# A change to a kernel

A Trainium2 kernel in raw Bass. Each change is traced through the code before it is run; then its result is given, and at the end why.

## The kernel

This version passes the check below. Parts that the changes do not touch are left out, as marked.

~~~python
import concourse.bass as bass
from concourse import mybir
from contextlib import ExitStack
def gnn_program(nc, x, src, dst, edge_attr, mlp_w, mlp_b, ew1, ew2, bn_g, bn_b, out):
    f32, f16, i32 = mybir.dt.float32, mybir.dt.float16, mybir.dt.int32
    ALU, ACT, AX = mybir.AluOpType, mybir.ActivationFunctionType, mybir.AxisListType
    P = 128
    N, D = x.shape
    E = src.shape[0]
    K_ATTR = edge_attr.shape[1]
    L = mlp_w.shape[0]
    HALVES = D // P
    BLOCKS = -(-N // P)
    TAIL = N - (BLOCKS - 1) * P
    LO, HI = 64, 49
    NP = LO * HI
    WIN = 16
    NW = NP // WIN
    WQ = LO // WIN
    WKEYS = BLOCKS * WIN
    WT = 3
    CAP = WT * P
    UN = 4
    CH = 448
    NCH = NP // CH
    LAST_CH = N - (NCH - 1) * CH
    EPP = 420
    EP = P * EPP
    ROWS = E // EPP
    REST = E - ROWS * EPP
    PAD_DST = 4000
    GRP = 2
    HALF = EP // GRP
    LC = 480
    LSTEPS = HALF // LC
    HCH = 70
    HSTEPS = EPP // HCH
    TW = 8
    DSCALE = 1024.0
    HSCALE = 256.0
    EPS = 1e-5
    BQ = 5
    NBQ = BLOCKS // BQ
    assert NP >= N and NP % CH == 0 and EP >= E + CAP and BLOCKS * P >= N and D == 2 * P
    assert HALF % LC == 0 and LSTEPS % 8 == 0 and EPP % HCH == 0 and HSTEPS % 2 == 0 and NW % UN == 0
    assert BLOCKS % BQ == 0 and TAIL <= LO
    ctx = ExitStack()
    with ctx:
        ctx.enter_context(nc.allow_non_contiguous_dma(reason="short tables, once"))
        def sb(name, shape, dt):
            return ctx.enter_context(nc.sbuf_tensor(name, shape, dt))
        def sem(name):
            return ctx.enter_context(nc.semaphore(name))
        edge_table = nc.dram_tensor("edge_table", [EP, TW], f32).ap()
        src_lo_dram = nc.dram_tensor("src_lo_dram", [EP], f16).ap()
        src_hi_dram = nc.dram_tensor("src_hi_dram", [EP], f16).ap()
        src_factor_dram = nc.dram_tensor("src_factor_dram", [EP], f32).ap()
        dst_factor_dram = nc.dram_tensor("dst_factor_dram", [NP], f32).ap()
        starts_dram = nc.dram_tensor("starts_dram", [NW], i32).ap()
        countsT = sb("countsT", [P, BLOCKS * NP], f16)
        hT = sb("hT", [P, HALVES * NP], f32)
# ... lines 62 to 66 left out
        iota_row = sb("iota_row", [P, CH], f16)
        zeros16 = sb("zeros16", [P, CH], f16)
        ident = sb("ident", [P, P], f32)
        win_node = sb("win_node", [P, NW], f32)
        win_key = sb("win_key", [P, NW], f32)
        starts_row = sb("starts_row", [1, NW], i32)
        flag_row = sb("flag_row", [1, 1], i32)
        edge_buf = sb("edge_buf", [P, UN, WT, TW], f32)
# ... lines 75 to 80 left out
        mv_a = sb("mv_a", [P, 2 * BLOCKS], f32)
        def early(lo, n, dt=f16):
            view = countsT[:, lo:lo + n]
            return view if dt == f16 else view.bitcast(dt)
        lo_bc = early(0, HALF)
        hi_bc = early(HALF, HALF)
        at = GRP * HALF
        oh_lo = early(at, 2 * HCH * LO).rearrange("p (b t v) -> p b t v", b=2, v=LO)
        oh_hi = early(at + 2 * HCH * LO, 2 * HCH * HI).rearrange("p (b t v) -> p b t v", b=2, v=HI)
        factor_rows = early(at, 2 * 2 * 4 * LC, f32).rearrange("p (b n) -> p b n", b=2)
        picked = early(at + 16 * LC, 2 * 2 * LC, f32).rearrange("p (b n) -> p b n", b=2)
        table_at = at + 2 * HCH * (LO + HI)
        table_tile = early(table_at, 2 * EPP * TW, f32).rearrange("p (e w) -> p e w", w=TW)
        assert 20 * LC <= 2 * HCH * (LO + HI) and table_at + 2 * EPP * TW <= BLOCKS * NP
        hs_f = hs[:, :].bitcast(f32)
        src_f = hs_f[:, 0:EPP]
        dst_f = hs_f[:, EPP:2 * EPP]
        src_i = hs_f[:, 2 * EPP:3 * EPP].bitcast(i32)
        dst_i = hs_f[:, 3 * EPP:4 * EPP].bitcast(i32)
        tmp_i = hs_f[:, 4 * EPP:5 * EPP].bitcast(i32)
        next_i = hs_f[:, 5 * EPP:6 * EPP].bitcast(i32)
# ... lines 102 to 105 left out
        attr = hT[:, 0:EPP * K_ATTR].rearrange("p (e k) -> p e k", k=K_ATTR)
        q = EPP * K_ATTR
        src_factor = hT[:, q:q + EPP]
        src_lo = hT[:, q + EPP:q + EPP + EPP // 2].bitcast(f16)
        src_hi = hT[:, q + EPP + EPP // 2:q + 2 * EPP].bitcast(f16)
        dst_lo = hT[:, q + 2 * EPP:q + 2 * EPP + EPP // 2].bitcast(f16)
        dst_hi = hT[:, q + 2 * EPP + EPP // 2:q + 3 * EPP].bitcast(f16)
        disorder = hT[:, q + 3 * EPP:q + 4 * EPP]
        q2 = q + 4 * EPP
# ... lines 115 to 121 left out
        group_of = hT[:, q2 + 512:q2 + 514]
        lanes = hT[:, q2 + 514:q2 + 515]
        lane_lo = hT[:, q2 + 515:q2 + 516]
        lane_hi = hT[:, q2 + 516:q2 + 517]
# ... lines 126 to 133 left out
        assert q2 + 600 + P <= HALVES * NP
        attr_sums = hT[0:K_ATTR, 0:NP]
        attr_parts = hT[0:K_ATTR, NP:2 * NP].bitcast(f16).rearrange("p (s n) -> p s n", s=2)
        work16 = work[:, :].bitcast(f16)
        oh_key = work16[:, 0:2 * WT * WKEYS].rearrange("p (b k v) -> p b k v", b=2, k=WT)
        o = 2 * WT * WKEYS
        oh_src = work16[:, o:o + 2 * WT * P].rearrange("p (b k v) -> p b k v", b=2, k=WT)
        o += 2 * WT * P
        oh_dst = work16[:, o:o + 2 * WT * WIN].rearrange("p (b k v) -> p b k v", b=2, k=WT)
        weights = work[:, 0:4 * D].rearrange("p (k n) -> p k n", k=4)
        agg = work[:, 4 * D:4 * D + 2 * CH].rearrange("p (f n) -> p f n", f=HALVES)
        dst_factor = work[:, 4 * D + 2 * CH:4 * D + 3 * CH]
        banks = [ctx.enter_context(nc.psum_tensor(f"bank{n}", [P, 512], f32)) for n in range(8)]
        s_pads, s_src, s_dst, s_next, s_attr = (sem(n) for n in ("s_pads", "s_src", "s_dst", "s_next", "s_attr"))
        s_iota, s_ident0, s_ident = sem("s_iota"), sem("s_ident0"), sem("s_ident")
        s_dve1, s_codes, s_codes_out, s_bc = sem("s_dve1"), sem("s_codes"), sem("s_codes_out"), sem("s_bc")
        s_hist_oh, s_hist_mm, s_hist, s_deg, s_rep = (sem(n) for n in ("s_hist_oh", "s_hist_mm", "s_hist", "s_deg", "s_rep"))
        s_clamped, s_sqrt, s_dblk = sem("s_clamped"), sem("s_sqrt"), sem("s_dblk")
        s_starts, s_starts_out, s_starts_in = sem("s_starts"), sem("s_starts_out"), sem("s_starts_in")
        s_bad, s_badsum = sem("s_bad"), sem("s_badsum")
        s_rowf, s_rowf_out = sem("s_rowf"), sem("s_rowf_out")
        s_match, s_look, s_picked, s_reduced, s_rows = (sem(n) for n in ("s_match", "s_look", "s_picked", "s_reduced", "s_rows"))
        s_rows_out = [sem("s_rows_out0"), sem("s_rows_out1")]
        s_factor, s_table, s_table_out, s_z = sem("s_factor"), sem("s_table"), sem("s_table_out"), sem("s_z")
        def edges_in(eng, tile, flat, count, signal):
            full, rest = count // EPP, count % EPP
            eng.dma_start(tile[0:full], flat[0:full * EPP].rearrange("(p e) -> p e", e=EPP)).then_inc(signal, 16)
            eng.dma_start(tile[full:full + 1, 0:rest], flat[full * EPP:count].unsqueeze(0)).then_inc(signal, 16)
        with nc.Block() as block:
            @block.gpsimd
            def _(pool):
                nc.gpsimd.memset(dst_i, PAD_DST)
                nc.gpsimd.memset(src_i, 0)
                nc.gpsimd.memset(next_i, PAD_DST)
                nc.gpsimd.memset(attr, 0.0).then_inc(s_pads, 1)
                nc.gpsimd.iota(iota_row[:, :], [[1, CH]], base=0, channel_multiplier=0,
                               allow_small_or_imprecise_dtypes=True)
                nc.gpsimd.iota(lanes, [[0, 1]], base=0, channel_multiplier=1, allow_small_or_imprecise_dtypes=True)
                nc.gpsimd.iota(steps5, [[WIN, 5]], base=0, channel_multiplier=0, allow_small_or_imprecise_dtypes=True)
                nc.gpsimd.iota(win_node[:, :], [[WIN, NW]], base=0, channel_multiplier=0,
                               allow_small_or_imprecise_dtypes=True)
                nc.gpsimd.iota(win_key[:, :], [[WKEYS, NW]], base=0, channel_multiplier=0,
                               allow_small_or_imprecise_dtypes=True).then_inc(s_iota, 1)
                nc.gpsimd.memset(zeros16[:, :], 0.0)
                nc.gpsimd.memset(ident[:, :], 0.0).then_inc(s_ident0, 1)
                pool.wait_ge(s_ident0, 1)
                nc.gpsimd.affine_select(out=ident[:, :], in_=ident[:, :], compare_op=ALU.not_equal, fill=1.0,
                                        base=0, pattern=[[-1, P]], channel_multiplier=1).then_inc(s_ident, 1)
            @block.sync
            def _(sp):
                sp.wait_ge(s_pads, 1)
                edges_in(sp, dst_i, dst, E, s_dst)
                edges_in(sp, src_i, src, E, s_src)
                edges_in(sp, next_i, dst[1:E], E - 1, s_next)
                sp.dma_start(attr[0:ROWS], edge_attr[0:ROWS * EPP, :].rearrange("(p e) k -> p e k", e=EPP)
                             ).then_inc(s_attr, 16)
                sp.dma_start(attr[ROWS:ROWS + 1, 0:REST], edge_attr[ROWS * EPP:E, :].unsqueeze(0)).then_inc(s_attr, 16)
                sp.wait_ge(s_codes, 1)
                sp.dma_start(src_lo_dram.rearrange("(p e) -> p e", e=EPP), src_lo).then_inc(s_codes_out, 16)
                sp.dma_start(src_hi_dram.rearrange("(p e) -> p e", e=EPP), src_hi).then_inc(s_codes_out, 16)
                sp.wait_ge(s_codes_out, 32)
                for g in range(GRP):
                    sp.dma_start(lo_bc[g * LO:(g + 1) * LO],
                                 src_lo_dram[g * HALF:(g + 1) * HALF].partition_broadcast(LO)).then_inc(s_bc, 16)
                    sp.dma_start(hi_bc[g * HI:(g + 1) * HI],
                                 src_hi_dram[g * HALF:(g + 1) * HALF].partition_broadcast(HI)).then_inc(s_bc, 16)
                sp.wait_ge(s_starts, 1)
                sp.dma_start(starts_dram.rearrange("(h q) -> q h", q=WQ), starts_i[0:WQ]).then_inc(s_starts_out, 16)
                sp.wait_ge(s_rowf, 1)
                sp.dma_start(dst_factor_dram.rearrange("(h l) -> l h", l=LO), t3[0:LO]).then_inc(s_rowf_out, 16)
                sp.wait_ge(s_starts_out, 16)
                sp.dma_start(starts_row[:, :], starts_dram.unsqueeze(0)).then_inc(s_starts_in, 16)
                with sp.Fori(0, LSTEPS // 8) as k:
                    for b in range(2):
                        sp.wait_ge(s_rows, k * 8 + 4 * b + 4)
                        sp.dma_start(src_factor_dram.rearrange("(g s n) -> g s n", g=GRP, n=4 * LC)
                                     [:, bass.ds(2 * k + b, 1), :].rearrange("g s n -> g (s n)"),
                                     factor_rows[0:GRP, b, :]).then_inc(s_rows_out[b], 16)
                for b in range(2):
                    sp.wait_ge(s_rows_out[b], 16 * (LSTEPS // 8))
                sp.dma_start(src_factor, src_factor_dram.rearrange("(p e) -> p e", e=EPP)).then_inc(s_factor, 16)
                sp.wait_ge(s_table, 1)
                sp.dma_start(edge_table.rearrange("(p e) w -> p (e w)", e=EPP),
                             table_tile.rearrange("p e w -> p (e w)")).then_inc(s_table_out, 16)
                sp.wait_ge(s_starts_in, 16)
                sp.wait_ge(s_rowf_out, 16)
                sp.wait_ge(s_table_out, 16)
            @block.vector
            def _(dve):
                steps = [0]
                def link(ins):
                    steps[0] += 1
                    ins.then_inc(s_dve1, 1)
                    dve.wait_ge(s_dve1, steps[0])
                dve.wait_ge(s_pads, 1)
                dve.wait_ge(s_iota, 1)
                link(nc.vector.memset(table_tile, 0.0))
                dve.wait_ge(s_dst, 32)
                link(nc.vector.tensor_copy(dst_f, dst_i))
                link(nc.vector.tensor_scalar(tmp_i, dst_i, LO - 1, None, ALU.bitwise_and))
                link(nc.vector.tensor_copy(dst_lo, tmp_i))
                link(nc.vector.tensor_scalar(tmp_i, dst_i, 6, None, ALU.logical_shift_right))
                link(nc.vector.tensor_copy(dst_hi, tmp_i))
                def hist(t0, b):
                    nc.vector.tensor_tensor(
                        oh_lo[:, b], iota_row[:, 0:LO].unsqueeze(1).broadcast_to([P, HCH, LO]),
                        dst_lo[:, bass.ds(t0, HCH)].unsqueeze(2).broadcast_to([P, HCH, LO]), ALU.is_equal)
                    nc.vector.tensor_tensor(
                        oh_hi[:, b], iota_row[:, 0:HI].unsqueeze(1).broadcast_to([P, HCH, HI]),
                        dst_hi[:, bass.ds(t0, HCH)].unsqueeze(2).broadcast_to([P, HCH, HI]), ALU.is_equal
                    ).then_inc(s_hist_oh, 1)
                for b in range(2):
                    hist(b * HCH, b)
                with dve.Fori(1, HSTEPS // 2) as k:
                    for b in range(2):
                        dve.wait_ge(s_hist_mm, 2 * k + b - 1)
                        hist((2 * k + b) * HCH, b)
                dve.wait_ge(s_src, 32)
                link(nc.vector.tensor_copy(src_f, src_i))
                link(nc.vector.tensor_scalar(tmp_i, src_i, LO - 1, None, ALU.bitwise_and))
                link(nc.vector.tensor_copy(src_lo, tmp_i))
                link(nc.vector.tensor_scalar(tmp_i, src_i, 6, None, ALU.logical_shift_right))
                nc.vector.tensor_copy(src_hi, tmp_i).then_inc(s_codes, 1)
                dve.wait_ge(s_codes, 1)
                link(nc.vector.tensor_scalar(tmp_i, src_i, P - 1, None, ALU.bitwise_and))
                link(nc.vector.tensor_copy(table_tile[:, :, 1], tmp_i))
                link(nc.vector.tensor_scalar(tmp_i, src_i, 7, None, ALU.logical_shift_right))
                link(nc.vector.scalar_tensor_tensor(table_tile[:, :, 0], dst_f, float(BLOCKS), tmp_i, ALU.mult, ALU.add))
                link(nc.vector.tensor_copy(table_tile[:, :, 2], dst_f))
                dve.wait_ge(s_next, 32)
                link(nc.vector.tensor_tensor(disorder, dst_i, next_i, ALU.is_gt))
                link(nc.vector.reduce_sum(bad, disorder, AX.X))
# ... lines 266 to 312 left out
                nc.vector.tensor_copy(flag_row[:, :], banks[5][0:1, 0:1])
                dve.wait_ge(s_bc, 16 * 2 * GRP)
                with dve.Fori(0, 7) as k:
                    part = lo_bc[:, bass.ds(k * (HALF // 7), HALF // 7)]
                    nc.vector.tensor_scalar(part, part, lane_lo, None, ALU.is_equal).then_inc(s_match, 1)
                with dve.Fori(0, LSTEPS // 8) as k:
                    for j in range(8):
                        n = k * 8 + j
                        dve.wait_ge(s_look, n + 1)
                        dve.wait_ge(s_reduced, n + 1)
                        nc.vector.scalar_tensor_tensor(
                            picked[0:GRP * HI, j % 2], hi_bc[0:GRP * HI, bass.ds(n * LC, LC)], lane_hi[0:GRP * HI],
                            banks[j % 2][0:GRP * HI, 0:LC], ALU.is_equal, ALU.mult).then_inc(s_picked, 1)
                dve.wait_ge(s_attr, 32)
                dve.wait_ge(s_factor, 16)
                link(nc.vector.tensor_tensor(attr, attr, src_factor.unsqueeze(2).broadcast_to([P, EPP, K_ATTR]), ALU.mult))
                link(nc.vector.tensor_copy(attr16[:, :, 0:K_ATTR], attr))
                link(nc.vector.tensor_tensor(attr16[:, :, K_ATTR:2 * K_ATTR], attr, attr16[:, :, 0:K_ATTR], ALU.subtract))
                nc.vector.tensor_copy(table_tile[:, :, 4:8], attr16.bitcast(f32)).then_inc(s_table, 1)
            @block.scalar
            def _(act):
                act.wait_ge(s_clamped, 1)
                nc.scalar.activation(t2, t1, ACT.Sqrt).then_inc(s_sqrt, 1)
                def rows(k, first):
                    for j in range(8):
                        if j % 4 == 0 and not first:
                            act.wait_ge(s_rows_out[j // 4], k * 16)
                        act.wait_ge(s_reduced, k * 8 + j + 3)
                        nc.scalar.copy(factor_rows[0:GRP, j // 4, (j % 4) * LC:(j % 4 + 1) * LC],
                                       banks[2 + j % 2][0:GRP, 0:LC]).then_inc(s_rows, 1)
                rows(0, True)
                with act.Fori(1, LSTEPS // 8) as k:
                    rows(k, False)
            @block.tensor
            def _(pe):
                pe.wait_ge(s_ident, 1)
                nc.tensor.matmul(banks[0][0:LO, 0:HI], zeros16[:, 0:LO], zeros16[:, 0:HI], start=True, stop=False)
                with pe.Fori(0, HSTEPS // 2) as k:
                    for b in range(2):
                        pe.wait_ge(s_hist_oh, 2 * k + b + 1)
                        for t in range(HCH):
                            last = nc.tensor.matmul(banks[0][0:LO, 0:HI], oh_lo[:, b, t, :], oh_hi[:, b, t, :],
                                                    start=False, stop=False)
                        last.then_inc(s_hist_mm, 1)
                nc.tensor.matmul(banks[0][0:LO, 0:HI], zeros16[:, 0:LO], zeros16[:, 0:HI], start=False,
                                 stop=True).then_inc(s_hist, 1)
                pe.wait_ge(s_deg, 1)
                nc.tensor.matmul(banks[1][:, 0:HI], twice[0:LO, :], t3[0:LO], start=True, stop=True)
                nc.tensor.matmul(banks[2][0:WQ, 0:HI], below[0:LO, 4:5].broadcast_to([LO, WQ]), t3[0:LO], start=True, stop=True)
                nc.tensor.matmul(banks[3][0:WQ, 0:HI], below[0:LO, 0:WQ], t3[0:LO], start=True, stop=True)
                nc.tensor.matmul(banks[4][0:WQ, 0:HI], within[0:LO], t3[0:LO], start=True, stop=True).then_inc(s_rep, 1)
                pe.wait_ge(s_bad, 1)
                nc.tensor.matmul(banks[5][0:1, 0:1], bad, ones1, start=True, stop=True).then_inc(s_badsum, 1)
                pe.wait_ge(s_dblk, 1)
                pe.wait_ge(s_match, 7)
                pe.sem_inc(s_reduced, 2)
                def look(n, j):
                    if j >= 2:
                        pe.wait_ge(s_picked, n - 1)
                    for s in range(2):
                        last = nc.tensor.matmul(banks[j % 2][0:GRP * HI, 0:LC], dblk[:, s, 0:GRP * HI],
                                                lo_bc[:, bass.ds(n * LC, LC)], start=(s == 0), stop=(s == 1))
                    last.then_inc(s_look, 1)
                with pe.Fori(0, LSTEPS // 8) as k:
                    look(k * 8, 0)
                    for j in range(8):
                        if j < 7:
                            look(k * 8 + j + 1, j + 1)
                        pe.wait_ge(s_picked, k * 8 + j + 1)
                        if j >= 2:
                            pe.wait_ge(s_rows, k * 8 + j - 1)
                        nc.tensor.matmul(banks[2 + j % 2][0:GRP, 0:LC], group_of[0:GRP * HI], picked[0:GRP * HI, j % 2],
                                         start=True, stop=True).then_inc(s_reduced, 1)
                    pe.wait_ge(s_rows, k * 8 + 8)
        s_edges = [sem(f"s_edges{j}") for j in range(UN)]
        s_onehots, s_window, s_taken = sem("s_onehots"), sem("s_window"), sem("s_taken")
        s_all_oh, s_all_mm, s_all_block, s_all_taken = (sem(n) for n in ("s_all_oh", "s_all_mm", "s_all_block", "s_all_taken"))
        s_sums, s_part, s_parts_in = sem("s_sums"), sem("s_part"), sem("s_parts_in")
        with nc.Block() as block:
            @block.sync
            def _(sp):
                irregular = sp.value_load(flag_row[0:1, 0:1])
                with sp.If(irregular > 0):
                    sp.nop()
                with sp.Else():
                    def fetch(k, first):
                        for j in range(UN):
                            w = UN * k + j
                            start = sp.value_load(starts_row[0:1, bass.ds(w, 1)], min_val=0, max_val=E)
                            if not first:
                                sp.wait_ge(s_window, w - UN + 1)
                            sp.dma_start(edge_buf[:, j].rearrange("p k w -> p (k w)"),
                                         edge_table[bass.ds(start, CAP), :].rearrange("(p k) w -> p (k w)", k=WT)
                                         ).then_inc(s_edges[j], 16)
                    fetch(0, True)
                    with sp.Fori(1, NW // UN) as k:
                        fetch(k, False)
                sp.wait_ge(s_part, 2)
                for s in range(2):
                    r = LO + K_ATTR * s
                    sp.dma_start(counts3[r:r + K_ATTR, BLOCKS - 1, :], attr_parts[:, s, :]).then_inc(s_parts_in, 16)
                sp.wait_ge(s_parts_in, 32)
            @block.vector
            def _(dve):
                irregular = dve.value_load(flag_row[0:1, 0:1])
                with dve.If(irregular > 0):
                    def all_edges(first, t, node0):
                        dve.wait_ge(s_all_mm, first)
                        for c in range(NCH):
                            last = nc.vector.tensor_scalar(all_dst[:, c * CH:(c + 1) * CH], iota_row[:, :], float(c * CH),
                                                           dst_f[:, bass.ds(t, 1)], ALU.add, ALU.is_equal)
                        if node0 is not None:
                            last = nc.vector.tensor_scalar(all_src, iota_row[:, 0:P], node0,
                                                           src_f[:, bass.ds(t, 1)], ALU.add, ALU.is_equal)
                        last.then_inc(s_all_oh, 1)
                    with dve.Fori(0, BLOCKS) as a:
                        with dve.Fori(0, EPP) as t:
                            all_edges(a * EPP + t + 1, t, win_node[:, bass.ds(a * (P // WIN), 1)])
                    with dve.Fori(0, EPP) as t:
                        all_edges(BLOCKS * EPP + t + 1, t, None)
                with dve.Else():
                    def onehots(k, first):
                        for j in range(UN):
                            w = UN * k + j
                            b = j % 2
                            dve.wait_ge(s_edges[j], 16 * k + 16)
                            if not (first and j < 2):
                                dve.wait_ge(s_window, w - 1)
                            for t in range(WT):
                                nc.vector.tensor_scalar(oh_key[:, b, t, :], iota_row[:, 0:WKEYS], win_key[:, bass.ds(w, 1)],
                                                        edge_buf[:, j, t, 0:1], ALU.add, ALU.is_equal)
                                nc.vector.tensor_scalar(oh_src[:, b, t, :], iota_row[:, 0:P], edge_buf[:, j, t, 1:2],
                                                        None, ALU.is_equal)
                                last = nc.vector.tensor_scalar(oh_dst[:, b, t, :], iota_row[:, 0:WIN],
                                                               win_node[:, bass.ds(w, 1)], edge_buf[:, j, t, 2:3],
                                                               ALU.add, ALU.is_equal)
                            last.then_inc(s_onehots, 1)
                    onehots(0, True)
                    with dve.Fori(1, NW // UN) as k:
                        onehots(k, False)
                dve.wait_ge(s_sums, 1)
                nc.vector.tensor_copy(attr_parts[:, 0, :], attr_sums).then_inc(s_part, 1)
                dve.wait_ge(s_part, 1)
                nc.vector.tensor_tensor(attr_parts[:, 1, :], attr_sums, attr_parts[:, 0, :], ALU.subtract).then_inc(s_part, 1)
            @block.tensor
            def _(pe):
                irregular = pe.value_load(flag_row[0:1, 0:1])
                with pe.If(irregular > 0):
                    def all_edges(base, lhsT, rows):
                        for c in range(NCH):
                            nc.tensor.matmul(banks[c][0:rows, 0:CH], zeros16[:, 0:rows], zeros16[:, :], start=True, stop=False)
                        with pe.Fori(0, EPP) as t:
                            pe.wait_ge(s_all_oh, base + t + 1)
                            parts = lhsT(t)
                            for w in parts:
                                for c in range(NCH):
                                    last = nc.tensor.matmul(banks[c][0:rows, 0:CH], w, all_dst[:, c * CH:(c + 1) * CH],
                                                            start=False, stop=False)
                            last.then_inc(s_all_mm, 1)
                        for c in range(NCH):
                            last = nc.tensor.matmul(banks[c][0:rows, 0:CH], zeros16[:, 0:rows], zeros16[:, :], start=False, stop=True)
                        last.then_inc(s_all_block, 1)
# ... lines 475 to 479 left out
                    all_edges(BLOCKS * EPP, lambda t: [attr16[:, bass.ds(t, 1), K_ATTR * s:K_ATTR * (s + 1)]
                                                       .rearrange("p o k -> p (o k)") for s in range(2)], K_ATTR)
                with pe.Else():
                    def products(k, first):
                        for j in range(UN):
                            w = UN * k + j
                            b = j % 2
                            pe.wait_ge(s_onehots, w + 1)
                            if not (first and j < 2):
                                pe.wait_ge(s_taken, w - 1)
                            for t in range(WT):
                                nc.tensor.matmul(banks[b][:, 0:WKEYS], oh_src[:, b, t, :], oh_key[:, b, t, :],
                                                 start=(t == 0), stop=(t == WT - 1))
                            for t in range(WT):
                                a16 = edge_buf[:, j, t, 4:8].bitcast(f16)
                                for s in range(2):
                                    last = nc.tensor.matmul(banks[2 + b][0:K_ATTR, 0:WIN], a16[:, K_ATTR * s:K_ATTR * (s + 1)],
                                                            oh_dst[:, b, t, :], start=(t == 0 and s == 0),
                                                            stop=(t == WT - 1 and s == 1))
                            last.then_inc(s_window, 1)
                    products(0, True)
                    with pe.Fori(1, NW // UN) as k:
                        products(k, False)
            @block.scalar
            def _(act):
                irregular = act.value_load(flag_row[0:1, 0:1])
                with act.If(irregular > 0):
# ... lines 507 to 541 left out
        EWR = slice(LO, LO + 2 * K_ATTR)
        x_again = countsT[:, 0:2 * BLOCKS * D].bitcast(f32).rearrange("p (i f) -> p i f", i=BLOCKS)
        out_tiles = countsT[:, 2 * BLOCKS * D:4 * BLOCKS * D].bitcast(f32).rearrange("p (i f) -> p i f", i=BLOCKS)
        def nodes(i):
            return P if i < BLOCKS - 1 else TAIL
        with nc.Block() as block:
# ... lines 548 to 580 left out
            def _(pool):
                nc.gpsimd.memset(ewt[:, :], 0.0).then_inc(s_ewparts, 1)
            @block.vector
            def _(dve):
                steps = [0]
                def link(ins):
                    steps[0] += 1
                    ins.then_inc(s_chain, 1)
                    dve.wait_ge(s_chain, steps[0])
# ... lines 590 to 621 left out
                CHAIN = 11
# ... lines 623 to 777 left out
_INS = ["x", "src", "dst", "edge_attr_4", "L0_gnn_mlp_w", "L0_gnn_mlp_b", "L0_gnn_ew1", "L0_gnn_ew2", "L0_gnn_bn_g", "L0_gnn_bn_b"]
def kernel(**inputs):
# ... lines 780 to 785 left out
    for name in _INS:
        a = _np.ascontiguousarray(inputs[name])
        arrays[f"in_{name}"] = a
        args.append(nc.dram_tensor(f"in_{name}", a.shape, _mybir.dt.from_np(a.dtype), kind="ExternalInput").ap())
    shape = inputs["x"].shape
    args.append(nc.dram_tensor("out_0", shape, _mybir.dt.float32, kind="ExternalOutput").ap())
# ... lines 792 to 795 left out
~~~

## The check

Each version is built for the chip and then run in the instruction-level simulator with its race detector on. The run must end, and the outputs must be finite and agree with the reference within bounds. A version can fail by a data race, a semaphore race, a deadlock, NaN or inf, wrong values, a read of memory that it has not written, or a refusal by the build. The simulator fills memory that was never written with NaN and refuses most reads of bytes that still belong to an earlier tile.

## Change 1, to the kernel above

~~~diff
--- before.py
+++ after.py
@@ -31,9 +31,11 @@
     PAD_DST = 4000
     GRP = 2
     HALF = EP // GRP
-    LC = 480
-    LSTEPS = HALF // LC
-    HCH = 70
+    LT = 6
+    LC = LO * LT
+    LUN = 10
+    LSTEPS = EPP // LT
+    HCH = 42
     HSTEPS = EPP // HCH
     TW = 8
     DSCALE = 1024.0
@@ -42,7 +44,7 @@
     BQ = 5
     NBQ = BLOCKS // BQ
     assert NP >= N and NP % CH == 0 and EP >= E + CAP and BLOCKS * P >= N and D == 2 * P
-    assert HALF % LC == 0 and LSTEPS % 8 == 0 and EPP % HCH == 0 and HSTEPS % 2 == 0 and NW % UN == 0
+    assert HALF == LO * EPP and LSTEPS % LUN == 0 and LT % 2 == 0 and EPP % HCH == 0 and HSTEPS % 2 == 0 and NW % UN == 0 and NW // UN % 2 == 1
     assert BLOCKS % BQ == 0 and TAIL <= LO
     ctx = ExitStack()
     with ctx:
@@ -54,7 +56,6 @@
         edge_table = nc.dram_tensor("edge_table", [EP, TW], f32).ap()
         src_lo_dram = nc.dram_tensor("src_lo_dram", [EP], f16).ap()
         src_hi_dram = nc.dram_tensor("src_hi_dram", [EP], f16).ap()
-        src_factor_dram = nc.dram_tensor("src_factor_dram", [EP], f32).ap()
         dst_factor_dram = nc.dram_tensor("dst_factor_dram", [NP], f32).ap()
         starts_dram = nc.dram_tensor("starts_dram", [NW], i32).ap()
         countsT = sb("countsT", [P, BLOCKS * NP], f16)
@@ -85,13 +86,15 @@
         lo_bc = early(0, HALF)
         hi_bc = early(HALF, HALF)
         at = GRP * HALF
-        oh_lo = early(at, 2 * HCH * LO).rearrange("p (b t v) -> p b t v", b=2, v=LO)
-        oh_hi = early(at + 2 * HCH * LO, 2 * HCH * HI).rearrange("p (b t v) -> p b t v", b=2, v=HI)
-        factor_rows = early(at, 2 * 2 * 4 * LC, f32).rearrange("p (b n) -> p b n", b=2)
-        picked = early(at + 16 * LC, 2 * 2 * LC, f32).rearrange("p (b n) -> p b n", b=2)
-        table_at = at + 2 * HCH * (LO + HI)
+        oh_lo = early(at, 2 * HCH * LO).rearrange("p (b v t) -> p b v t", b=2, v=LO)
+        oh_hi = early(at + 2 * HCH * LO, 2 * HCH * HI).rearrange("p (b v t) -> p b v t", b=2, v=HI)
+        digit_of = early(at + 2 * HCH * (LO + HI), HCH * LO).rearrange("p (v t) -> p v t", v=LO)
+        picked = early(at, 2 * 2 * LC, f32).rearrange("p (b t v) -> p b t v", b=2, v=LO)
+        table_at = at + 2 * HCH * (LO + HI) + HCH * LO
         table_tile = early(table_at, 2 * EPP * TW, f32).rearrange("p (e w) -> p e w", w=TW)
-        assert 20 * LC <= 2 * HCH * (LO + HI) and table_at + 2 * EPP * TW <= BLOCKS * NP
+        assert 4 * LC <= 2 * HCH * (LO + HI) and table_at + 2 * EPP * TW <= BLOCKS * NP
+        lo_bc3 = lo_bc.rearrange("p (q t) -> p q t", t=EPP)
+        hi_bc3 = hi_bc.rearrange("p (q t) -> p q t", t=EPP)
         hs_f = hs[:, :].bitcast(f32)
         src_f = hs_f[:, 0:EPP]
         dst_f = hs_f[:, EPP:2 * EPP]
@@ -134,12 +137,22 @@
         assert q2 + 600 + P <= HALVES * NP
         attr_sums = hT[0:K_ATTR, 0:NP]
         attr_parts = hT[0:K_ATTR, NP:2 * NP].bitcast(f16).rearrange("p (s n) -> p s n", s=2)
+        TILES = UN * WT
+        wide = hT[:, NP:2 * NP].bitcast(f16)
+        oh_src = wide[:, 0:2 * TILES * P].rearrange("p (b v n) -> p b v n", b=2, v=P)
+        o = 2 * TILES * P
+        oh_dst = wide[:, o:o + 2 * TILES * WIN].rearrange("p (b n v) -> p b n v", b=2, n=TILES)
+        o += 2 * TILES * WIN
+        lane16 = wide[:, o:o + 2 * TILES].rearrange("p (b n) -> p b n", b=2)
+        o += 2 * TILES
+        own_key = wide[:, o:o + 4 * TILES].bitcast(f32).rearrange("p (b n) -> p b n", b=2)
+        o += 4 * TILES
+        assert NP + o // 2 <= 2 * NP - (TILES * P + TILES * WIN) // 2
+        lane_of = wide[:, 2 * NP - TILES * P:2 * NP].rearrange("p (v n) -> p v n", v=P)
+        node_of = wide[:, 2 * NP - TILES * P - TILES * WIN:2 * NP - TILES * P]
+        assert q2 + 600 + P <= 2 * NP - (TILES * P + TILES * WIN) // 2
         work16 = work[:, :].bitcast(f16)
-        oh_key = work16[:, 0:2 * WT * WKEYS].rearrange("p (b k v) -> p b k v", b=2, k=WT)
-        o = 2 * WT * WKEYS
-        oh_src = work16[:, o:o + 2 * WT * P].rearrange("p (b k v) -> p b k v", b=2, k=WT)
-        o += 2 * WT * P
-        oh_dst = work16[:, o:o + 2 * WT * WIN].rearrange("p (b k v) -> p b k v", b=2, k=WT)
+        oh_key = work16[:, 0:UN * WT * WKEYS].rearrange("p (b k v) -> p b k v", b=UN, k=WT)
         weights = work[:, 0:4 * D].rearrange("p (k n) -> p k n", k=4)
         agg = work[:, 4 * D:4 * D + 2 * CH].rearrange("p (f n) -> p f n", f=HALVES)
         dst_factor = work[:, 4 * D + 2 * CH:4 * D + 3 * CH]
@@ -152,9 +165,8 @@
         s_starts, s_starts_out, s_starts_in = sem("s_starts"), sem("s_starts_out"), sem("s_starts_in")
         s_bad, s_badsum = sem("s_bad"), sem("s_badsum")
         s_rowf, s_rowf_out = sem("s_rowf"), sem("s_rowf_out")
-        s_match, s_look, s_picked, s_reduced, s_rows = (sem(n) for n in ("s_match", "s_look", "s_picked", "s_reduced", "s_rows"))
-        s_rows_out = [sem("s_rows_out0"), sem("s_rows_out1")]
-        s_factor, s_table, s_table_out, s_z = sem("s_factor"), sem("s_table"), sem("s_table_out"), sem("s_z")
+        s_match, s_look, s_picked, s_reduced = (sem(n) for n in ("s_match", "s_look", "s_picked", "s_reduced"))
+        s_pads2, s_table, s_table_out = sem("s_pads2"), sem("s_table"), sem("s_table_out")
         def edges_in(eng, tile, flat, count, signal):
             full, rest = count // EPP, count % EPP
             eng.dma_start(tile[0:full], flat[0:full * EPP].rearrange("(p e) -> p e", e=EPP)).then_inc(signal, 16)
@@ -162,10 +174,15 @@
         with nc.Block() as block:
             @block.gpsimd
             def _(pool):
-                nc.gpsimd.memset(dst_i, PAD_DST)
-                nc.gpsimd.memset(src_i, 0)
-                nc.gpsimd.memset(next_i, PAD_DST)
-                nc.gpsimd.memset(attr, 0.0).then_inc(s_pads, 1)
+                nc.gpsimd.memset(next_i[96:P], PAD_DST)
+                nc.gpsimd.memset(attr[96:P], 0.0).then_inc(s_pads2, 1)
+                pool.wait_ge(s_pads2, 1)
+                nc.gpsimd.iota(digit_of, [[1, LO], [0, HCH]], base=0, channel_multiplier=0,
+                               allow_small_or_imprecise_dtypes=True)
+                nc.gpsimd.iota(lane_of, [[1, P], [0, TILES]], base=0, channel_multiplier=0,
+                               allow_small_or_imprecise_dtypes=True)
+                nc.gpsimd.iota(node_of, [[WIN, UN], [0, WT], [1, WIN]], base=0, channel_multiplier=0,
+                               allow_small_or_imprecise_dtypes=True)
                 nc.gpsimd.iota(iota_row[:, :], [[1, CH]], base=0, channel_multiplier=0,
                                allow_small_or_imprecise_dtypes=True)
                 nc.gpsimd.iota(lanes, [[0, 1]], base=0, channel_multiplier=1, allow_small_or_imprecise_dtypes=True)
@@ -182,8 +199,9 @@
             @block.sync
             def _(sp):
                 sp.wait_ge(s_pads, 1)
+                edges_in(sp, src_i, src, E, s_src)
                 edges_in(sp, dst_i, dst, E, s_dst)
-                edges_in(sp, src_i, src, E, s_src)
+                sp.wait_ge(s_pads2, 1)
                 edges_in(sp, next_i, dst[1:E], E - 1, s_next)
                 sp.dma_start(attr[0:ROWS], edge_attr[0:ROWS * EPP, :].rearrange("(p e) k -> p e k", e=EPP)
                              ).then_inc(s_attr, 16)
@@ -203,15 +221,6 @@
                 sp.dma_start(dst_factor_dram.rearrange("(h l) -> l h", l=LO), t3[0:LO]).then_inc(s_rowf_out, 16)
                 sp.wait_ge(s_starts_out, 16)
                 sp.dma_start(starts_row[:, :], starts_dram.unsqueeze(0)).then_inc(s_starts_in, 16)
-                with sp.Fori(0, LSTEPS // 8) as k:
-                    for b in range(2):
-                        sp.wait_ge(s_rows, k * 8 + 4 * b + 4)
-                        sp.dma_start(src_factor_dram.rearrange("(g s n) -> g s n", g=GRP, n=4 * LC)
-                                     [:, bass.ds(2 * k + b, 1), :].rearrange("g s n -> g (s n)"),
-                                     factor_rows[0:GRP, b, :]).then_inc(s_rows_out[b], 16)
-                for b in range(2):
-                    sp.wait_ge(s_rows_out[b], 16 * (LSTEPS // 8))
-                sp.dma_start(src_factor, src_factor_dram.rearrange("(p e) -> p e", e=EPP)).then_inc(s_factor, 16)
                 sp.wait_ge(s_table, 1)
                 sp.dma_start(edge_table.rearrange("(p e) w -> p (e w)", e=EPP),
                              table_tile.rearrange("p e w -> p (e w)")).then_inc(s_table_out, 16)
@@ -225,41 +234,39 @@
                     steps[0] += 1
                     ins.then_inc(s_dve1, 1)
                     dve.wait_ge(s_dve1, steps[0])
-                dve.wait_ge(s_pads, 1)
-                dve.wait_ge(s_iota, 1)
-                link(nc.vector.memset(table_tile, 0.0))
+                nc.vector.memset(src_i[96:P], 0)
+                nc.vector.memset(dst_i[96:P], PAD_DST).then_inc(s_pads, 1)
+                nc.vector.memset(table_tile[:, :, 3:4], 0.0)
+                dve.wait_ge(s_src, 32)
+                link(nc.vector.tensor_scalar(tmp_i, src_i, LO - 1, None, ALU.bitwise_and))
+                link(nc.vector.tensor_copy(src_lo, tmp_i))
+                link(nc.vector.tensor_scalar(tmp_i, src_i, 6, None, ALU.logical_shift_right))
+                nc.vector.tensor_copy(src_hi, tmp_i).then_inc(s_codes, 1)
+                dve.wait_ge(s_codes, 1)
                 dve.wait_ge(s_dst, 32)
-                link(nc.vector.tensor_copy(dst_f, dst_i))
                 link(nc.vector.tensor_scalar(tmp_i, dst_i, LO - 1, None, ALU.bitwise_and))
                 link(nc.vector.tensor_copy(dst_lo, tmp_i))
                 link(nc.vector.tensor_scalar(tmp_i, dst_i, 6, None, ALU.logical_shift_right))
                 link(nc.vector.tensor_copy(dst_hi, tmp_i))
+                dve.wait_ge(s_iota, 1)
                 def hist(t0, b):
-                    nc.vector.tensor_tensor(
-                        oh_lo[:, b], iota_row[:, 0:LO].unsqueeze(1).broadcast_to([P, HCH, LO]),
-                        dst_lo[:, bass.ds(t0, HCH)].unsqueeze(2).broadcast_to([P, HCH, LO]), ALU.is_equal)
-                    nc.vector.tensor_tensor(
-                        oh_hi[:, b], iota_row[:, 0:HI].unsqueeze(1).broadcast_to([P, HCH, HI]),
-                        dst_hi[:, bass.ds(t0, HCH)].unsqueeze(2).broadcast_to([P, HCH, HI]), ALU.is_equal
-                    ).then_inc(s_hist_oh, 1)
+                    for oh, digit, size in ((oh_lo, dst_lo, LO), (oh_hi, dst_hi, HI)):
+                        last = nc.vector.tensor_tensor(oh[:, b], digit_of[:, 0:size], digit[:, bass.ds(t0, HCH)]
+                                                       .unsqueeze(1).broadcast_to([P, size, HCH]), ALU.is_equal)
+                    last.then_inc(s_hist_oh, 1)
                 for b in range(2):
                     hist(b * HCH, b)
                 with dve.Fori(1, HSTEPS // 2) as k:
                     for b in range(2):
                         dve.wait_ge(s_hist_mm, 2 * k + b - 1)
                         hist((2 * k + b) * HCH, b)
-                dve.wait_ge(s_src, 32)
                 link(nc.vector.tensor_copy(src_f, src_i))
-                link(nc.vector.tensor_scalar(tmp_i, src_i, LO - 1, None, ALU.bitwise_and))
-                link(nc.vector.tensor_copy(src_lo, tmp_i))
-                link(nc.vector.tensor_scalar(tmp_i, src_i, 6, None, ALU.logical_shift_right))
-                nc.vector.tensor_copy(src_hi, tmp_i).then_inc(s_codes, 1)
-                dve.wait_ge(s_codes, 1)
+                link(nc.vector.tensor_copy(dst_f, dst_i))
                 link(nc.vector.tensor_scalar(tmp_i, src_i, P - 1, None, ALU.bitwise_and))
                 link(nc.vector.tensor_copy(table_tile[:, :, 1], tmp_i))
                 link(nc.vector.tensor_scalar(tmp_i, src_i, 7, None, ALU.logical_shift_right))
-                link(nc.vector.scalar_tensor_tensor(table_tile[:, :, 0], dst_f, float(BLOCKS), tmp_i, ALU.mult, ALU.add))
-                link(nc.vector.tensor_copy(table_tile[:, :, 2], dst_f))
+                nc.vector.scalar_tensor_tensor(table_tile[:, :, 0], dst_f, float(BLOCKS), tmp_i, ALU.mult, ALU.add)
+                nc.vector.tensor_copy(table_tile[:, :, 2], dst_f)
                 dve.wait_ge(s_next, 32)
                 link(nc.vector.tensor_tensor(disorder, dst_i, next_i, ALU.is_gt))
                 link(nc.vector.reduce_sum(bad, disorder, AX.X))
@@ -315,16 +322,23 @@
                 with dve.Fori(0, 7) as k:
                     part = lo_bc[:, bass.ds(k * (HALF // 7), HALF // 7)]
                     nc.vector.tensor_scalar(part, part, lane_lo, None, ALU.is_equal).then_inc(s_match, 1)
-                with dve.Fori(0, LSTEPS // 8) as k:
-                    for j in range(8):
-                        n = k * 8 + j
+                with dve.Fori(0, LSTEPS // LUN) as k:
+                    for j in range(LUN):
+                        n = k * LUN + j
                         dve.wait_ge(s_look, n + 1)
                         dve.wait_ge(s_reduced, n + 1)
                         nc.vector.scalar_tensor_tensor(
-                            picked[0:GRP * HI, j % 2], hi_bc[0:GRP * HI, bass.ds(n * LC, LC)], lane_hi[0:GRP * HI],
-                            banks[j % 2][0:GRP * HI, 0:LC], ALU.is_equal, ALU.mult).then_inc(s_picked, 1)
+                            picked[0:GRP * HI, j % 2].rearrange("p t v -> p v t"),
+                            hi_bc3[0:GRP * HI, :, bass.ds(n * LT, LT)], lane_hi[0:GRP * HI],
+                            banks[j % 2][0:GRP * HI, 0:LC].rearrange("p (v t) -> p v t", t=LT),
+                            ALU.is_equal, ALU.mult).then_inc(s_picked, 1)
+                dve.wait_ge(s_reduced, LSTEPS + 2)
+                for odd in range(2):
+                    for g in range(GRP):
+                        last = nc.vector.tensor_copy(src_factor[g * LO:(g + 1) * LO, odd:EPP:2],
+                                                     banks[2][odd * LO:(odd + 1) * LO, g:EPP:2])
+                link(last)
                 dve.wait_ge(s_attr, 32)
-                dve.wait_ge(s_factor, 16)
                 link(nc.vector.tensor_tensor(attr, attr, src_factor.unsqueeze(2).broadcast_to([P, EPP, K_ATTR]), ALU.mult))
                 link(nc.vector.tensor_copy(attr16[:, :, 0:K_ATTR], attr))
                 link(nc.vector.tensor_tensor(attr16[:, :, K_ATTR:2 * K_ATTR], attr, attr16[:, :, 0:K_ATTR], ALU.subtract))
@@ -333,16 +347,6 @@
             def _(act):
                 act.wait_ge(s_clamped, 1)
                 nc.scalar.activation(t2, t1, ACT.Sqrt).then_inc(s_sqrt, 1)
-                def rows(k, first):
-                    for j in range(8):
-                        if j % 4 == 0 and not first:
-                            act.wait_ge(s_rows_out[j // 4], k * 16)
-                        act.wait_ge(s_reduced, k * 8 + j + 3)
-                        nc.scalar.copy(factor_rows[0:GRP, j // 4, (j % 4) * LC:(j % 4 + 1) * LC],
-                                       banks[2 + j % 2][0:GRP, 0:LC]).then_inc(s_rows, 1)
-                rows(0, True)
-                with act.Fori(1, LSTEPS // 8) as k:
-                    rows(k, False)
             @block.tensor
             def _(pe):
                 pe.wait_ge(s_ident, 1)
@@ -351,7 +355,7 @@
                     for b in range(2):
                         pe.wait_ge(s_hist_oh, 2 * k + b + 1)
                         for t in range(HCH):
-                            last = nc.tensor.matmul(banks[0][0:LO, 0:HI], oh_lo[:, b, t, :], oh_hi[:, b, t, :],
+                            last = nc.tensor.matmul(banks[0][0:LO, 0:HI], oh_lo[:, b, :, t], oh_hi[:, b, :, t],
                                                     start=False, stop=False)
                         last.then_inc(s_hist_mm, 1)
                 nc.tensor.matmul(banks[0][0:LO, 0:HI], zeros16[:, 0:LO], zeros16[:, 0:HI], start=False,
@@ -367,25 +371,25 @@
                 pe.wait_ge(s_match, 7)
                 pe.sem_inc(s_reduced, 2)
                 def look(n, j):
-                    if j >= 2:
-                        pe.wait_ge(s_picked, n - 1)
                     for s in range(2):
                         last = nc.tensor.matmul(banks[j % 2][0:GRP * HI, 0:LC], dblk[:, s, 0:GRP * HI],
-                                                lo_bc[:, bass.ds(n * LC, LC)], start=(s == 0), stop=(s == 1))
+                                                lo_bc3[:, :, bass.ds(n * LT, LT)], start=(s == 0), stop=(s == 1))
                     last.then_inc(s_look, 1)
-                with pe.Fori(0, LSTEPS // 8) as k:
-                    look(k * 8, 0)
-                    for j in range(8):
-                        if j < 7:
-                            look(k * 8 + j + 1, j + 1)
-                        pe.wait_ge(s_picked, k * 8 + j + 1)
-                        if j >= 2:
-                            pe.wait_ge(s_rows, k * 8 + j - 1)
-                        nc.tensor.matmul(banks[2 + j % 2][0:GRP, 0:LC], group_of[0:GRP * HI], picked[0:GRP * HI, j % 2],
-                                         start=True, stop=True).then_inc(s_reduced, 1)
-                    pe.wait_ge(s_rows, k * 8 + 8)
+                def reduce(n, j):
+                    pe.wait_ge(s_picked, n + 1)
+                    for m in range(LT // 2):
+                        last = nc.tensor.matmul(banks[2][:, bass.ds((n * (LT // 2) + m) * GRP, GRP)],
+                                                picked[0:GRP * HI, j % 2, 2 * m:2 * m + 2, :].rearrange("p t v -> p (t v)"),
+                                                group_of[0:GRP * HI], start=True, stop=True)
+                    last.then_inc(s_reduced, 1)
+                with pe.Fori(0, LSTEPS // LUN) as k:
+                    look(k * LUN, 0)
+                    for j in range(LUN):
+                        if j < LUN - 1:
+                            look(k * LUN + j + 1, j + 1)
+                        reduce(k * LUN + j, j)
         s_edges = [sem(f"s_edges{j}") for j in range(UN)]
-        s_onehots, s_window, s_taken = sem("s_onehots"), sem("s_window"), sem("s_taken")
+        s_onehots, s_window, s_taken, s_keys = sem("s_onehots"), sem("s_window"), sem("s_taken"), sem("s_keys")
         s_all_oh, s_all_mm, s_all_block, s_all_taken = (sem(n) for n in ("s_all_oh", "s_all_mm", "s_all_block", "s_all_taken"))
         s_sums, s_part, s_parts_in = sem("s_sums"), sem("s_part"), sem("s_parts_in")
         with nc.Block() as block:
@@ -431,25 +435,37 @@
                     with dve.Fori(0, EPP) as t:
                         all_edges(BLOCKS * EPP + t + 1, t, None)
                 with dve.Else():
-                    def onehots(k, first):
+                    flat = edge_buf[:, :, :, :].rearrange("p j t w -> p (j t) w")
+                    def onehots(k, b, first):
+                        if not first:
+                            dve.wait_ge(s_window, UN * (k - 1))
                         for j in range(UN):
-                            w = UN * k + j
-                            b = j % 2
                             dve.wait_ge(s_edges[j], 16 * k + 16)
-                            if not (first and j < 2):
-                                dve.wait_ge(s_window, w - 1)
+                        nc.vector.tensor_tensor(own_key[:, b].rearrange("p (j t) -> p j t", j=UN), edge_buf[:, :, :, 0],
+                                                win_key[:, bass.ds(UN * k, UN)].unsqueeze(2).broadcast_to([P, UN, WT]),
+                                                ALU.subtract)
+                        nc.vector.tensor_copy(lane16[:, b], flat[:, :, 1]).then_inc(s_keys, 1)
+                        nc.vector.scalar_tensor_tensor(oh_dst[:, b], flat[:, :, 2:3].broadcast_to([P, TILES, WIN]),
+                                                       win_node[:, bass.ds(UN * k, 1)],
+                                                       node_of.rearrange("p (n v) -> p n v", v=WIN),
+                                                       ALU.subtract, ALU.is_equal)
+                        dve.wait_ge(s_keys, k + 1)
+                        nc.vector.tensor_tensor(oh_src[:, b], lane_of,
+                                                lane16[:, b].unsqueeze(1).broadcast_to([P, P, TILES]), ALU.is_equal)
+                        for j in range(UN):
+                            if not (first and b == 0):
+                                dve.wait_ge(s_window, UN * k + j - UN + 1)
                             for t in range(WT):
-                                nc.vector.tensor_scalar(oh_key[:, b, t, :], iota_row[:, 0:WKEYS], win_key[:, bass.ds(w, 1)],
-                                                        edge_buf[:, j, t, 0:1], ALU.add, ALU.is_equal)
-                                nc.vector.tensor_scalar(oh_src[:, b, t, :], iota_row[:, 0:P], edge_buf[:, j, t, 1:2],
-                                                        None, ALU.is_equal)
-                                last = nc.vector.tensor_scalar(oh_dst[:, b, t, :], iota_row[:, 0:WIN],
-                                                               win_node[:, bass.ds(w, 1)], edge_buf[:, j, t, 2:3],
-                                                               ALU.add, ALU.is_equal)
+                                n = WT * j + t
+                                last = nc.vector.tensor_scalar(oh_key[:, j, t, :], iota_row[:, 0:WKEYS],
+                                                               own_key[:, b, n:n + 1], None, ALU.is_equal)
                             last.then_inc(s_onehots, 1)
-                    onehots(0, True)
-                    with dve.Fori(1, NW // UN) as k:
-                        onehots(k, False)
+                    onehots(0, 0, True)
+                    onehots(1, 1, True)
+                    with dve.Fori(1, NW // UN // 2) as k:
+                        onehots(2 * k, 0, False)
+                        onehots(2 * k + 1, 1, False)
+                    onehots(NW // UN - 1, 0, False)
                 dve.wait_ge(s_sums, 1)
                 nc.vector.tensor_copy(attr_parts[:, 0, :], attr_sums).then_inc(s_part, 1)
                 dve.wait_ge(s_part, 1)
@@ -480,7 +496,7 @@
                     all_edges(BLOCKS * EPP, lambda t: [attr16[:, bass.ds(t, 1), K_ATTR * s:K_ATTR * (s + 1)]
                                                        .rearrange("p o k -> p (o k)") for s in range(2)], K_ATTR)
                 with pe.Else():
-                    def products(k, first):
+                    def products(k, half, first):
                         for j in range(UN):
                             w = UN * k + j
                             b = j % 2
@@ -488,18 +504,23 @@
                             if not (first and j < 2):
                                 pe.wait_ge(s_taken, w - 1)
                             for t in range(WT):
-                                nc.tensor.matmul(banks[b][:, 0:WKEYS], oh_src[:, b, t, :], oh_key[:, b, t, :],
+                                n = WT * j + t
+                                nc.tensor.matmul(banks[b][:, 0:WKEYS], oh_src[:, half, :, n], oh_key[:, j, t, :],
                                                  start=(t == 0), stop=(t == WT - 1))
                             for t in range(WT):
+                                n = WT * j + t
                                 a16 = edge_buf[:, j, t, 4:8].bitcast(f16)
                                 for s in range(2):
                                     last = nc.tensor.matmul(banks[2 + b][0:K_ATTR, 0:WIN], a16[:, K_ATTR * s:K_ATTR * (s + 1)],
-                                                            oh_dst[:, b, t, :], start=(t == 0 and s == 0),
+                                                            oh_dst[:, half, n, :], start=(t == 0 and s == 0),
                                                             stop=(t == WT - 1 and s == 1))
                             last.then_inc(s_window, 1)
-                    products(0, True)
-                    with pe.Fori(1, NW // UN) as k:
-                        products(k, False)
+                    products(0, 0, True)
+                    products(1, 1, False)
+                    with pe.Fori(1, NW // UN // 2) as k:
+                        products(2 * k, 0, False)
+                        products(2 * k + 1, 1, False)
+                    products(NW // UN - 1, 0, False)
             @block.scalar
             def _(act):
                 irregular = act.value_load(flag_row[0:1, 0:1])
~~~

### Trace

**Step 1. Hunks in order.**
- Constants: `LT=6`, `LC=384`, `LUN=10`, `LSTEPS=70`, `HCH=42`, `HSTEPS=10`.
- `src_factor_dram`, `factor_rows`, `s_rows`, `s_rows_out`, `s_factor` and `s_z` go. `oh_lo`, `oh_hi` and `picked` change layout, and `digit_of`, `lo_bc3`, `hi_bc3` arrive.
- `oh_src`, `oh_dst`, `lane16`, `own_key`, `lane_of` and `node_of` lie in the upper half of `hT`; `oh_key` has four slots in `work`.
- Pool pads only partitions 96:128 and adds three iotas; vector pads `src_i` and `dst_i`; sync loads `src` first.
- Vector order changes, and the table memset shrinks to column 3.
- Lookup: banks 0 and 1 as before; the reduction goes into bank 2 and is read by vector.
- Window loop: one-hots per group of four windows, `s_keys` new, `half` on the tensor engine.

**Step 2. Sizes.** `LAST_CH` and `TAIL` with `BLOCKS % 5 == 0` give `BLOCKS=25`, so `countsT` has 78400 f16 columns. `at=53760`, the histogram one-hots take 9492, `digit_of` 2688, so `table_at=65940`, and 6720 more ends at 72660. In range. `HALF=26880=64*420`. `NW//UN=49` is odd. `wide` has 6272 f16: `oh_src` 3072, `oh_dst` to 3456, `lane16` to 3480, `own_key` to 3528. `node_of` starts at 4544 and `lane_of` at 4736. No overlap, and 3480 is even for the f32 view. `oh_key` needs 4800 f16, or 2400 f32 columns of `work`; the printed uses of `work` reach 2368. Its declaration is left out, so nothing is concluded from it.

**Step 3. Are the unpadded partitions all written?** `edges_in` fills rows 0 to ROWS-1 and part of row ROWS. Padding from 96 suffices if `ROWS >= 96`, that is E at least 40320, and one more for `next_i`, which loads E - 1. E is not printed as a number, but EP=53760 is sized for it. The two vector memsets precede both loads through `s_pads`, placed on the second; the queue is strict FIFO. `next_i` and `attr` wait for `s_pads2`, whose increment is on the second pool memset. Each Q7 core handles its own partitions in turn, and completion takes all eight cores, so the first memset is covered.

**Step 4. Table columns without the full memset.** Column 3 has the memset, 1, 0 and 2 have their own writes, and 4:8 are written before `s_table`. All eight are written. The two unlinked table writes read `tmp_i` and `dst_f` after linked producers.

**Step 5. Histogram.** `digit_of[p,v,t]=v`, `[P,64,42]` against `dst_lo` broadcast on dim 1: shapes match; for HI the first 49 rows are used. The read follows `dve.wait_ge(s_iota, 1)`, which comes after the three new pool iotas. Buffer b at chunk 2 waits for `s_hist_mm >= 1`, the last chunk 9 for 8, so chunk n-2 is done each time. The tensor engine takes `oh_lo[:, b, :, t]`, a stride of 42 elements along the partition: legal.

**Step 6. Lookup order.** Does losing `pe.wait_ge(s_picked, n - 1)` let `look` overwrite a bank still being read? `look(n+1)` writes the bank of n-1. Before it stands `reduce(n-1)` with `pe.wait_ge(s_picked, n)`, so pick n-1 has finished. n=2: `reduce(0)` has waited for 1. Trip boundary n=10: `reduce(9)` waited for 10, so both banks are free. LUN is even, so parity holds. Closed by the wait in `reduce`.
Vector at n=2 waits for `s_reduced >= 3`, which is 2 plus reduce 0; at n=69 for 70, meaning reduces 0 to 67 are done. `picked` slots are safe. The final wait is 72 = 2+70.

**Step 7. Reduction values.** Bank 0 column is v*6+t; `hi_bc3` and `lo_bc3` have the same (q,t) order. `picked` is stored (t,v). A stationary slice has 2*64=128 columns over 98 partitions, moving `group_of` is `[98,2]`, output `[128,2]` at column (3n+m)*2+g. Last: (69*3+2)*2=418, through 419, within 512. Row is odd*64+v. The copy takes `g:420:2`, 210 columns, to `src_factor[g*64+v, odd:420:2]`, also 210. Right mapping. Each `start=True` clears the bank's written-bits, but the PSUM page of the Trainium skill says bits are cleared, not data, and nothing accumulates between column pairs. Complete values stay readable.
Does vector read bank 2 while the tensor engine writes it? The wait for 72 excludes it. Earlier vector reads of bank 2 lie partly in omitted lines, but vector's printed `s_match` increments follow them in its FIFO, and the tensor engine waits for 7.

**Step 8. One-hot reuse.** Group k uses half k%2. `wait_ge(s_window, UN*(k-1))`: k=2 waits for 4, so group 0's products are done; k=48 waits for 188, groups to 46. `oh_key[j]` at k=1, j=0 waits for 1; at k=48, j=3 for 192, window 191 being that slot's last user. No wait looks forward, so no cycle: the products of group k-1 need only one-hots already issued.
Loop cover: 0, 1, then 2 to 47 by `Fori(1,24)`, then 48; both engines alike.

**Step 9. Edge buffer.** Vector now reads all four slots at group start, after all four `s_edges` waits. Could fetch k+1 overwrite slot 0 under those reads? It waits for window 4k, whose matmul waits for `s_onehots >= 4k+1`, attached after the grouped reads. Closed. Window w's `a16` read also ends before its `s_window`.

**Step 10. Same-engine read after write.** `lane16` is read after `s_keys >= k+1`, attached to its write. `own_key` was written one instruction earlier; the FIFO completes it by then. It is used as a pointer scalar only after this wait.

**Step 11. Window values.** Key minus 400w gives 0 to 399, matching `iota_row`; UN win_keys spread over WT tiles. `dst-64k` equals `16j+v`, as `node_of` has it. Lane 0 to 127 is exact in f16. `oh_src[:, half, :, n]` is `[128,128]`. Operands are SBUF and dtypes legal.

**Step 12. Upper `hT` lifetimes.** `oh_src` covers `disorder` and small lookup tables, dead after the first block. `attr_parts` overlaps it in four partitions, written after `s_sums`; the scalar code raising it is left out, and it is unchanged and must follow the last window. `lane_of` and `node_of` start at column 5408, above the asserted limit of 4088 for `K_ATTR=4`. Closed on the printed lines.

**Step 13. Forecast.** No fault follows from any step. The riskiest new access is the group read of `edge_buf` with the doubled `oh_src`, closed by `sp.wait_ge(s_window, w - UN + 1)` and `dve.wait_ge(s_window, UN * (k - 1))`. What remains is the unseen size of `work`. A pass is expected.

Verdict before the run: it passes the check (chance of passing: 80 in 100).

### Result

The version passed the check.

## Why change 1 passed

A near version failed with a data race:

~~~text
RaceCondition: Serialization hazard (Pool instruction with Q7 core 0 writing SBUF partitions 96-111 then Pool instruction with Q7 core 6 writing SBUF partitions 96-111): the earlier instruction is Pool instruction #6 and engine Pool is only synchronized with Pool instructions through #4 when the current instruction issues; two Q7 cores both reading, or both writing, the same 16 SBUF partitions at the same time can corrupt data and hang the Pool engine (seen on trn2 hardware). Make the Pool engine wait for the earlier instruction's completion before it issues the current one.
Earlier instruction:
[cut]
~~~

From that version to this one:

~~~diff
--- before.py
+++ after.py
@@ -167,5 +167,5 @@
         s_rowf, s_rowf_out = sem("s_rowf"), sem("s_rowf_out")
         s_match, s_look, s_picked, s_reduced = (sem(n) for n in ("s_match", "s_look", "s_picked", "s_reduced"))
-        s_pads2, s_table, s_table_out, s_z = sem("s_factor"), sem("s_table"), sem("s_table_out"), sem("s_z")
+        s_pads2, s_table, s_table_out = sem("s_pads2"), sem("s_table"), sem("s_table_out")
         def edges_in(eng, tile, flat, count, signal):
             full, rest = count // EPP, count % EPP
@@ -177,4 +177,5 @@
                 nc.gpsimd.memset(next_i[96:P], PAD_DST)
                 nc.gpsimd.memset(attr[96:P], 0.0).then_inc(s_pads2, 1)
+                pool.wait_ge(s_pads2, 1)
                 nc.gpsimd.iota(digit_of, [[1, LO], [0, HCH]], base=0, channel_multiplier=0,
                                allow_small_or_imprecise_dtypes=True)
~~~

The place most easily broken is the Pool queue at the start. `nc.gpsimd.memset(next_i[96:P], PAD_DST)` and `nc.gpsimd.memset(attr[96:P], 0.0)` start at partition 96, so their Q7 core 0 writes 96-111. The next instruction, the iota into `digit_of`, starts at partition 0, where core 6 owns 96-111. The tensors are different; the clash is between two cores on the same 16 partitions.

The near version issued that iota with no wait. Its message reports core 0 writing 96-111, then core 6 writing 96-111, with Pool synchronized only through #4 while the earlier instruction is #6. Instruction #6 is likely the `attr` memset and the later one likely the `digit_of` iota; the message prints neither name.

Here `pool.wait_ge(s_pads2, 1)` stands between them. The increment is on the `attr` memset and, by the GPSIMD page, fires only when all eight cores have finished. The earlier `next_i` memset uses the same core map, so each core has finished it first.

The deciding rule comes from the message: Pool must wait for the earlier instruction before issuing one in which another core writes those partitions. The GPSIMD page agrees that consecutive Pool instructions are no barrier between cores. In the kernel before the change, the memsets and iotas of that Pool block whose views are printed took all 128 partitions, so they started at partition 0 and each core kept its own partitions. A chip run: not run.

The trace in hindsight. The forecast was right, but the deciding risk was never raised. Step 1 lists the 96:128 pads and three iotas and leaves out `pool.wait_ge(s_pads2, 1)`; step 3 uses `s_pads2` only for the sync loads.

One step is false. Step 8 says the products of group k-1 "need only one-hots already issued"; they also wait at `pe.wait_ge(s_taken, w - 1)`, and the scalar code raising `s_taken` is left out.

Step 2 rested on the unprinted size of `work`, step 3 on the unprinted E, steps 7 and 12 on left-out lines. The pass settles, for the simulator, that `work` holds `oh_key`, that the padding suffices and that no deadlock occurs.

To carry over. When a Pool write is narrowed to start at a partition other than 0, map Q7 cores from each operand's start and check for a wait on its completion before the next Pool instruction in which a different core writes the same 16 partitions, even if the tensors differ.
